# A change to a kernel

A Trainium2 kernel in Tile for eight cores. Each change is traced through the code before it is run; then its result is given, and at the end why.

## The reference

~~~python
import numpy as np
import jax
import jax.numpy as jnp
def _softmax(x, axis=-1):
    return jax.nn.softmax(x, axis=axis)
def _gelu(x):
    return jax.nn.gelu(x, approximate=True)
def _silu(x):
    return jax.nn.silu(x)
def _sigmoid(x):
    return jax.nn.sigmoid(x)
def _layernorm(x, axis=-1, eps=1e-05):
    m = jnp.mean(x, axis=axis, keepdims=True)
    v = jnp.var(x, axis=axis, keepdims=True)
    return (x - m) / jnp.sqrt(v + eps)
def _scatter_add(tgt, idx, src, axis=0):
    return tgt.at[idx].add(src)
def _segment_sum(src, seg, n):
    return jax.ops.segment_sum(src, seg, n)
kernel_name = 'mk_adj_seq_d2_adj_r2_e6bbbb'
def setup_float32(seed: int=0):
    np.random.seed(seed)
    _w = jnp.asarray
    def _rec_inputs():
        import jax
        import jax.numpy as jnp
        _gk = jax.random.key(0)
        x = -0.0005207 + 1.001 * jax.random.normal(jax.random.fold_in(_gk, 1), (128, 64, 128), jnp.float32)
        _a = jax.random.bernoulli(jax.random.fold_in(_gk, 2), 0.0625, (128, 64, 64))
        _a = jnp.logical_or(_a, jnp.swapaxes(_a, -1, -2))
        _a = jnp.logical_or(_a, jnp.eye(64, dtype=bool))
        _af = _a.astype(jnp.float32)
        _af = _af * jax.random.uniform(jax.random.fold_in(_gk, 3), (128, 64, 64), jnp.float32, 0.05, 0.000488281)
        adj = _af
        return (x, adj)
    x, adj = _rec_inputs()
    def _L0_gnn_setup():
        import jax, jax.numpy as jnp
        import numpy as np
        EPS = 0.001
        key = jax.random.key(0)
        k1, k2, k3, k4 = jax.random.split(key, 4)
        B, N, F = (8, 1024, 128)
        x = jax.random.normal(k1, (B, N, F), dtype=jnp.float32)
        a = jax.random.uniform(k2, (B, N, N), dtype=jnp.float32) / N
        W = jax.random.normal(k3, (F, F), dtype=jnp.float32) * (1.0 / np.sqrt(F))
        b = jnp.zeros((F,), dtype=jnp.float32)
        gamma = jnp.ones((F,), dtype=jnp.float32)
        beta = jnp.zeros((F,), dtype=jnp.float32)
        return {'x': x, 'a': a, 'W': W, 'b': b, 'gamma': gamma, 'beta': beta}
    _L0_gnn_all = _L0_gnn_setup()
    _L0_gnn_in = {k: v for k, v in _L0_gnn_all.items() if k in ('W', 'b', 'gamma', 'beta')}
    del _L0_gnn_all
    def _L1_gnn_setup():
        import jax, jax.numpy as jnp
        import numpy as np
        B, N, D, H = (32, 64, 128, 128)
        LN_EPS = 1e-05
        def _mlp(x, W1, b1, g, beta, W2, b2):
            h = x @ W1 + b1
            mu = jnp.mean(h, axis=-1, keepdims=True)
            var = jnp.var(h, axis=-1, keepdims=True)
            h = (h - mu) * jax.lax.rsqrt(var + LN_EPS) * g + beta
            h = jax.nn.gelu(h, approximate=False)
            return h @ W2 + b2
        key = jax.random.key(0)
        ks = jax.random.split(key, 10)
        s = lambda fan_in: 1.0 / np.sqrt(fan_in)
        return {'slots': jax.random.normal(ks[0], (B, N, D), dtype=jnp.float32), 'adjacency': jax.random.uniform(ks[1], (B, N, N), dtype=jnp.float32), 'We1': jax.random.uniform(ks[2], (2 * D, H), minval=-s(2 * D), maxval=s(2 * D), dtype=jnp.float32), 'be1': jnp.zeros((H,), jnp.float32), 'ge': jnp.ones((H,), jnp.float32), 'bge': jnp.zeros((H,), jnp.float32), 'We2': jax.random.uniform(ks[3], (H, D), minval=-s(H), maxval=s(H), dtype=jnp.float32), 'be2': jnp.zeros((D,), jnp.float32), 'Wn1': jax.random.uniform(ks[4], (2 * D, H), minval=-s(2 * D), maxval=s(2 * D), dtype=jnp.float32), 'bn1': jnp.zeros((H,), jnp.float32), 'gn': jnp.ones((H,), jnp.float32), 'bgn': jnp.zeros((H,), jnp.float32), 'Wn2': jax.random.uniform(ks[5], (H, D), minval=-s(H), maxval=s(H), dtype=jnp.float32), 'bn2': jnp.zeros((D,), jnp.float32)}
    _L1_gnn_all = _L1_gnn_setup()
    _L1_gnn_in = {k: v for k, v in _L1_gnn_all.items() if k in ('We1', 'be1', 'ge', 'bge', 'We2', 'be2', 'Wn1', 'bn1', 'gn', 'bgn', 'Wn2', 'bn2')}
    del _L1_gnn_all
    return {'x': x, 'adj': adj, 'L0_gnn_W': _L0_gnn_in['W'], 'L0_gnn_b': _L0_gnn_in['b'], 'L0_gnn_gamma': _L0_gnn_in['gamma'], 'L0_gnn_beta': _L0_gnn_in['beta'], 'L1_gnn_We1': _L1_gnn_in['We1'], 'L1_gnn_be1': _L1_gnn_in['be1'], 'L1_gnn_ge': _L1_gnn_in['ge'], 'L1_gnn_bge': _L1_gnn_in['bge'], 'L1_gnn_We2': _L1_gnn_in['We2'], 'L1_gnn_be2': _L1_gnn_in['be2'], 'L1_gnn_Wn1': _L1_gnn_in['Wn1'], 'L1_gnn_bn1': _L1_gnn_in['bn1'], 'L1_gnn_gn': _L1_gnn_in['gn'], 'L1_gnn_bgn': _L1_gnn_in['bgn'], 'L1_gnn_Wn2': _L1_gnn_in['Wn2'], 'L1_gnn_bn2': _L1_gnn_in['bn2']}
def reference_float32(x, adj, L0_gnn_W, L0_gnn_b, L0_gnn_gamma, L0_gnn_beta, L1_gnn_We1, L1_gnn_be1, L1_gnn_ge, L1_gnn_bge, L1_gnn_We2, L1_gnn_be2, L1_gnn_Wn1, L1_gnn_bn1, L1_gnn_gn, L1_gnn_bgn, L1_gnn_Wn2, L1_gnn_bn2):
    import jax
    import jax.numpy as jnp
    def _L0_gnn_ref(x, a, W, b, gamma, beta):
        import jax, jax.numpy as jnp
        import numpy as np
        EPS = 0.001
        h = jnp.einsum('bnm,bmf->bnf', a, x @ W) + b
        mu = jnp.mean(h, axis=1, keepdims=True)
        var = jnp.var(h, axis=1, keepdims=True)
        hn = (h - mu) * jax.lax.rsqrt(var + EPS) * gamma + beta
        s = hn * jax.nn.sigmoid(hn)
        return s + x
    def _L1_gnn_ref(slots, adjacency, We1, be1, ge, bge, We2, be2, Wn1, bn1, gn, bgn, Wn2, bn2):
        import jax, jax.numpy as jnp
        import numpy as np
        B, N, D, H = (32, 64, 128, 128)
        LN_EPS = 1e-05
        def _mlp(x, W1, b1, g, beta, W2, b2):
            h = x @ W1 + b1
            mu = jnp.mean(h, axis=-1, keepdims=True)
            var = jnp.var(h, axis=-1, keepdims=True)
            h = (h - mu) * jax.lax.rsqrt(var + LN_EPS) * g + beta
            h = jax.nn.gelu(h, approximate=False)
            return h @ W2 + b2
        b, n, d = slots.shape
        ei = jnp.broadcast_to(slots[:, :, None, :], (b, n, n, d))
        ej = jnp.broadcast_to(slots[:, None, :, :], (b, n, n, d))
        edge_feat = jnp.concatenate([ei, ej], axis=-1)
        edge_out = _mlp(edge_feat, We1, be1, ge, bge, We2, be2)
        mask = 1.0 - jnp.eye(n, dtype=slots.dtype)
        w = adjacency * mask
        messages = jnp.einsum('bij,bijd->bid', w, edge_out)
        node_input = jnp.concatenate([slots, messages], axis=-1)
        delta = _mlp(node_input, Wn1, bn1, gn, bgn, Wn2, bn2)
        return slots + delta
    x = _L0_gnn_ref(x, adj, L0_gnn_W, L0_gnn_b, L0_gnn_gamma, L0_gnn_beta)
    x = _L1_gnn_ref(x, adj, L1_gnn_We1, L1_gnn_be1, L1_gnn_ge, L1_gnn_bge, L1_gnn_We2, L1_gnn_be2, L1_gnn_Wn1, L1_gnn_bn1, L1_gnn_gn, L1_gnn_bgn, L1_gnn_Wn2, L1_gnn_bn2)
    return x
_drawn_inputs = setup_float32
def setup_float32(seed=0):
    import zlib
    import numpy as np
    out = dict(_drawn_inputs(seed))
    spreads = {'L0_gnn_b': (0.0, 0.8),
     'L0_gnn_gamma': (1.0, 0.2),
     'L0_gnn_beta': (0.0, 0.1),
     'L1_gnn_be1': (0.0, 0.8),
     'L1_gnn_ge': (1.0, 0.6),
     'L1_gnn_bge': (0.0, 0.8),
     'L1_gnn_be2': (0.0, 0.713),
     'L1_gnn_bn1': (0.0, 0.1),
     'L1_gnn_gn': (1.0, 0.2),
     'L1_gnn_bgn': (0.0, 0.27),
     'L1_gnn_bn2': (0.0, 0.1)}
    factors = {}
    for name, (base, spread) in spreads.items():
        noise = np.random.default_rng([zlib.crc32(name.encode()), seed]).standard_normal(out[name].shape)
        drawn = base * np.exp(spread * noise) if base else spread * noise
        out[name] = jnp.asarray(drawn.astype(out[name].dtype))
    for name, factor in factors.items():
        out[name] = (out[name] * factor).astype(out[name].dtype)
    return out
def setup_inputs():
    return {k: jnp.asarray(v).astype(jnp.bfloat16) for k, v in setup_float32(0).items()}
def reference(**inputs):
    out = reference_float32(**{k: v.astype(jnp.float32) for k, v in inputs.items()})
    return jax.tree.map(lambda v: v.astype(jnp.bfloat16), out)
~~~

## The kernel

This version passes the check below. Lines that stand in the diff are not repeated here, as marked.

~~~python
import concourse.tile as tile
import concourse.bass as bass
from concourse import mybir
BF = mybir.dt.bfloat16
F32 = mybir.dt.float32
I32 = mybir.dt.int32
# ... lines 7 to 13 stand in the diff
def kernel(tc, ins, outs):
    nc = tc.nc
    V, P, S_, T_, SY = nc.vector, nc.gpsimd, nc.scalar, nc.tensor, nc.sync
    from contextlib import ExitStack
    with ExitStack() as es:
        cp = es.enter_context(tc.sbuf_pool(name="cp", bufs=1))
        wk = es.enter_context(tc.sbuf_pool(name="wk", bufs=2))
        sm = es.enter_context(tc.sbuf_pool(name="sm", bufs=4))
        pm = es.enter_context(tc.psum_pool(name="pm", bufs=2))
        pa = es.enter_context(tc.psum_pool(name="pa", bufs=1))
        pw = es.enter_context(tc.psum_pool(name="pw", bufs=3))
        AD = cp.tile([128, NP, 2, 64], BF, name="AD")
        x2 = cp.tile([128, NP, 128], BF, name="x2")
        adv = ins["adj"].rearrange("(t g) n m -> (g n) t m", g=2)
        xv = ins["x"].rearrange("(t g) n k -> (g n) t k", g=2)
        def col(nm):
            return ins[nm].rearrange("(p o) -> p o", o=1)
        def row(nm):
            return ins[nm].rearrange("(o p) -> o p", o=1)
        W = cp.tile([128, 128], BF, name="W")
        We1 = cp.tile([128, 2, 128], BF, name="We1")
        cols = cp.tile([128, 8], BF, name="cols")
        cnames = ["L0_gnn_gamma", "L0_gnn_beta", "L1_gnn_be1", "L1_gnn_ge", "L1_gnn_gn", "L1_gnn_bgn", "L1_gnn_be2"]
        be1r = cp.tile([128, 128], BF, name="be1r")
        We2 = cp.tile([128, 128], BF, name="We2")
        Wn1 = cp.tile([128, 2, 128], BF, name="Wn1")
        Wn2 = cp.tile([128, 128], BF, name="Wn2")
        bn2r = cp.tile([128, 128], BF, name="bn2r")
        BN = cp.tile([128, 128], BF, name="BN")
# ... lines 43 to 126 stand in the diff
            ccol(SY, 5)
        x1T = cp.tile([128, NP, 128], BF, name="x1T")
        WS = cp.tile([128, NP, 128], BF, name="WS")
        BR = cp.tile([128, 128], BF, name="BR")
        W21 = cp.tile([128, 128], BF, name="W21")
        be2z = cp.tile([128, 128], BF, name="be2z")
        ones0 = cp.tile([128, 128], BF, name="ones0")
        e1 = cp.tile([128, 1], F32, name="e1")
        def L0(t0, t1):
            n = t1 - t0
            G = 2 * n
            if t0:
                P.tensor_copy(out=AD[:, t0:t1, 1, :], in_=AD[:, t0:t1, 0, :])
                yield
# ... lines 141 to 192 stand in the diff
        def nodeconsts():
            P.memset(be2z[:], 0.0)
            P.tensor_copy(out=be2z[:, 0:1], in_=cols[:, 6:7])
            P.memset(ones0[:], 0.0)
            P.memset(ones0[:, 0:1], 1.0)
            P.tensor_copy(out=e1[:], in_=ident[:, 1:2])
            P.tensor_copy(out=c32[:], in_=cols[:, 4:6])
            wt = pw.tile([128, 128], BF, name="wt", tag="w")
            T_.transpose(wt[:], We2[:], ident[:])
            we2T = cp.tile([128, 128], BF, name="we2T")
            V.tensor_copy(out=we2T[:], in_=wt[:])
            yield
            pp = pw.tile([128, 256], F32, name="pp", tag="w")
            T_.matmul(pp[:, 0:128], lhsT=we2T[:], rhs=Wn1[:, 1], start=True, stop=True)
            T_.matmul(pp[:, 128:256], lhsT=be2z[:], rhs=Wn1[:, 1], start=True, stop=False)
            T_.matmul(pp[:, 128:256], lhsT=ident[:], rhs=BN[:], start=False, stop=True)
            V.tensor_copy(out=W21[:], in_=pp[:, 0:128])
            V.tensor_copy(out=BR[:], in_=pp[:, 128:256])
            yield
        def wsrows(t0, t1):
            n = t1 - t0
            pp = pw.tile([128, 512], F32, name="pws", tag="w")
            T_.matmul(pp[:, 0:128 * n], lhsT=ones0[:], rhs=Wagg[:, t0:t1].rearrange("p t g b u -> p (t g b u)"), start=True, stop=True)
            V.tensor_scalar(out=WS[:, t0:t1].rearrange("p t n -> p (t n)"), in0=pp[:, 0:128 * n], scalar1=e1[:, 0:1], scalar2=None, op0=A.add)
            yield
        def L1a(t, eng):
            MV = MVb[t % NS]
# ... lines 220 to 225 stand in the diff
            eng.tensor_tensor(out=SQ[:], in0=QP[:], in1=QP[:], op=A.mult)
            QPm = wk.tile([128, 288], BF, name="QPm")
            P.memset(QPm[:, 256:288], 0.0)
            qm = QPm[:, 0:256].rearrange("p (g c) -> p g c", g=2)
            P.tensor_copy(out=qm[:, :, 32:96], in_=QP[:, 0:128].rearrange("p (g c) -> p g c", g=2))
            P.tensor_copy(out=bass.AP(qm.tensor, qm.offset, [list(qm.ap[0]), [128, 2], [96, 2], [1, 32]]),
                          in_=QP[:, 128:256].rearrange("p (g v c) -> p g v c", g=2, v=2))
# ... lines 233 to 274 stand in the diff
            D = Dm[t % 2]
            Rt, Rb = RR[t]
# ... lines 277 to 300 stand in the diff
        pts, Gs = {}, {}
        def smm(k):
            t, g, c = k // 8, (k // 4) % 2, k % 4
            pts[k] = pm.tile([128, 8, 128], F32, name="pt")
            for b in range(8):
                T_.matmul(pts[k][:, b], lhsT=Sb[t % NS][:, g, 8 * c + b], rhs=MVb[t % NS][:, 2 * g + c // 2], start=True, stop=True)
        def gelu(k):
            Gs[k] = wk.tile([128, 8, 128], BF, name="G", bufs=3)
            S_.activation(Gs[k][:], pts[k][:], AF.Gelu)
        def agg(k):
            t, g, c = k // 8, (k // 4) % 2, k % 4
            for b in range(8):
                i = 8 * c + b
                T_.matmul(ags[t][:, g * 64 + 2 * i:g * 64 + 2 * i + 2], lhsT=Gs[k][:, b], rhs=Wagg[:, t, g, i], start=True, stop=True)
        def node(t, cc, recv, every):
            aT = wk.tile([128, 128], BF, name="aT")
            V.tensor_copy(out=aT[:], in_=ags[t])
            yield
            H = AG[:, 2]
            T_.matmul(H, lhsT=x1T[:, t], rhs=Wn1[:, 0], start=True, stop=False)
            T_.matmul(H, lhsT=WS[:, t], rhs=BR[:], start=False, stop=False)
            T_.matmul(H, lhsT=aT[:], rhs=W21[:], start=False, stop=True)
            yield
            Hs = wk.tile([128, 128], F32, name="Hs")
            V.tensor_copy(out=Hs[:], in_=H)
            st = sm.tile([128, 6], F32, name="nst")
            V.bn_stats(out=st[:], in_=Hs[:])
            mv = sm.tile([128, 2], F32, name="nmv")
            V.bn_aggr(out=mv[:], in_=st[:])
            rs = sm.tile([128, 1], F32, name="nrs")
            V.tensor_scalar(out=rs[:], in0=mv[:, 1:2], scalar1=1e-5, scalar2=None, op0=A.add)
            P.tensor_tensor(out=rs[:], in0=rs[:], in1=mhalf[:, 0:1], op=A.pow)
            yield
            hn = wk.tile([128, 128], BF, name="nhn")
            V.tensor_scalar(out=hn[:], in0=Hs[:], scalar1=mv[:, 0:1], scalar2=rs[:, 0:1], op0=A.subtract, op1=A.mult)
            yield
            hT = AG[:, 3].bitcast(BF)[:, 0:128]
            T_.transpose(hT, hn[:], ident[:])
            yield
            gT = wk.tile([128, 128], BF, name="ngT")
            S_.activation(gT[:], hT, AF.Gelu, scale=c32[:, 0:1], bias=c32[:, 1:2])
            yield
            O = AG[:, 2]
            T_.matmul(O, lhsT=x1T[:, t], rhs=ident[:], start=True, stop=False)
            T_.matmul(O, lhsT=gT[:], rhs=Wn2[:], start=False, stop=True)
            yield
            V.tensor_tensor(out=mine[:, t], in0=O, in1=bn2r[:], op=A.add)
            cc.remote_dma_broadcast_einops(every[t][:], mine[:, t], remote_sem=recv[t], repeat="R p f -> S p R f")
            cc.wait_inc(recv[t], 16, acquire=[every[t][:]])
            yield
        def store(t):
            SY.dma_start(out=outs[0].rearrange("(r t g) n d -> t (g n) r d", r=8, t=8)[t], in_=every[t][:])
# ... lines 353 to 369 stand in the diff
            def chain(*gs):
# ... lines 371 to 383 stand in the diff
            with tc.manual_schedule():
                smm(0)
                for k in range(8 * NP):
                    t, c = k // 8, k % 8
                    for e in plan[t]:
                        if e[0] == c:
                            live.append(e)
                    if k + 1 < 8 * NP:
                        smm(k + 1)
                    gelu(k)
                    if k:
                        agg(k - 1)
                    nxt = []
                    for e in live:
                        alive = True
                        for _ in range(e[1]):
                            if next(e[2], "end") == "end":
                                alive = False
                                break
                        if alive:
                            nxt.append(e)
                    live = nxt
                agg(8 * NP - 1)
                for e in live:
                    for _ in e[2]:
                        pass
                for _ in nd(NP - 1):
                    pass
                for _ in chain(store(NP - 2), store(NP - 1)):
                    pass
~~~

## The check

Each version is built for the chip and then run in the instruction-level simulator with its race detector on. The run must end, and the outputs must be finite and agree with the reference within bounds. A version can fail by a data race, a semaphore race, a deadlock, NaN or inf, wrong values, a read of memory that it has not written, or a refusal by the build. The simulator fills memory that was never written with NaN and refuses most reads of bytes that still belong to an earlier tile. Tile gives a tile its slot at its first write; tiles of one tag take their slots in the order in which the code first writes them, while other ready work may be reordered; a deadlock over slots is found when the kernel is built.

## Change 1, to the kernel above

~~~diff
--- before.py
+++ after.py
@@ -7,7 +7,9 @@
 A = mybir.AluOpType
 AF = mybir.ActivationFunctionType
 NP = 8
-MAGIC = float(0x5F3759DF)
+MAGIC = float(0x5F1FFFF9)
+C1 = 0.703952253
+C0 = 0.703952253 * 2.38924456
 def input_shard_spec():
     sh = (("core_a", "core_b", "hbm"), None, None)
     return {"x": sh, "adj": sh}
@@ -43,84 +45,91 @@
         def ccol(eng, q):
             eng.dma_start(out=cols[:, q:q + 1], in_=col(cnames[q]))
         ident = cp.tile([128, 128], BF, name="ident")
-        V.memset(ident[:], 1.0)
-        P.affine_select(out=ident[:], in_=ident[:], compare_op=A.is_equal, fill=0.0, base=0, pattern=[[-1, 128]], channel_multiplier=1)
         warm = cp.tile([128, 1], F32, name="warm")
-        V.memset(warm[:], 0.0)
-        SY.dma_start(out=AD[:, 0:2, 0, :], in_=adv[:, 0:2])
-        S_.dma_start(out=AD[:, 0:2, 1, :], in_=adv[:, 0:2])
-        SY.dma_start(out=x2[:, 0:2], in_=xv[:, 0:2])
-        S_.dma_start(out=W[:], in_=ins["L0_gnn_W"][:, :])
-        SY.dma_start(out=We1[:], in_=ins["L1_gnn_We1"].rearrange("(a k) h -> k a h", a=2))
-        S_.activation(warm[:], warm[:], AF.Gelu)
-        ccol(S_, 0)
-        ccol(SY, 1)
-        SY.dma_start(out=be1r[:], in_=row("L1_gnn_be1").broadcast_to([128, 128]))
-        ccol(S_, 2)
-        ccol(S_, 3)
         AT2 = cp.tile([128, NP, 128], BF, name="AT2")
-        V.memset(AT2[:].rearrange("p a b -> p (a b)").bitcast(F32), 0.0)
         zt = cp.tile([128, 2048], BF, name="zt")
-        V.memset(zt[:].bitcast(F32), 0.0)
         Wagg = cp.tile([128, NP, 2, 32, 2], BF, name="Wagg")
-        P.memset(Wagg[:], 0.0)
-        half = cp.tile([128, 128], BF, name="half")
-        V.memset(half[:], 0.5)
-        V.memset(BN[:], 0.0)
+        half = cp.tile([128, 512], BF, name="half")
         eye = cp.tile([128, 64], BF, name="eye")
-        V.tensor_copy(out=eye[0:64], in_=ident[0:64, 0:64])
-        V.tensor_copy(out=eye[64:128], in_=ident[64:128, 64:128])
         wmask = cp.tile([128, 32], BF, name="wmask")
-        V.memset(wmask[:], 1.0)
-        P.affine_select(out=wmask[0:64], in_=wmask[0:64], compare_op=A.not_equal, fill=0.0, base=0, pattern=[[-2, 32]], channel_multiplier=1)
-        P.affine_select(out=wmask[64:128], in_=wmask[64:128], compare_op=A.not_equal, fill=0.0, base=-1, pattern=[[-2, 32]], channel_multiplier=1)
+        mhalf = cp.tile([128, 8], F32, name="mhalf")
         NS = 3
         Sb = [cp.tile([128, 2, 32, 128], BF, name=f"S{q}") for q in range(NS)]
         MVb = [cp.tile([128, 4, 128], BF, name=f"MV{q}") for q in range(NS)]
         Dm = [nc.dram_tensor(f"Dm{q}", [2, 2, 32, 32, 64], BF) for q in range(2)]
+        gamh = cp.tile([128, 1], F32, name="gamh")
+        beth = cp.tile([128, 1], F32, name="beth")
+        wsum = cp.tile([128, 2], F32, name="wsum")
+        Wc = cp.tile([128, 2, 128], BF, name="Wc")
+        be1h = cp.tile([128, 1], F32, name="be1h")
+        bmean = cp.tile([128, 1], F32, name="bmean")
+        dg = cp.tile([128, 128], BF, name="dg")
+        gef = cp.tile([128, 1], F32, name="gef")
+        c32 = cp.tile([128, 2], F32, name="c32")
         def sconst(q):
             if q:
                 SY.dma_start(out=Sb[q][96:128].rearrange("p a b c -> p (a b c)"), in_=Sb[0][96:128].rearrange("p a b c -> p (a b c)"))
             SY.dma_start(out=MVb[q][96:97], in_=ins["L1_gnn_bge"].rearrange("(a o p) -> a o p", a=1, o=1).broadcast_to([1, 4, 128]))
         def dzero(q):
             SY.dma_start(out=Dm[q][:].rearrange("g v a i j -> (g v a) (i j)"), in_=zt[:])
-        for q in range(NS):
-            P.memset(MVb[q][96:128], 0.0)
-        P.memset(Sb[0][96:128].rearrange("p a b c -> p (a b c)").bitcast(I32), 0x3F803F80)
-        dzero(0)
-        sconst(0)
-        SY.dma_start(out=AD[:, 2:, 0, :], in_=adv[:, 2:])
-        SY.dma_start(out=x2[:, 2:], in_=xv[:, 2:])
-        dzero(1)
-        sconst(1)
-        mhalf = cp.tile([128, 8], F32, name="mhalf")
-        V.memset(mhalf[:], -0.5)
-        gamh = cp.tile([128, 1], F32, name="gamh")
-        V.tensor_scalar(out=gamh[:], in0=cols[:, 0:1], scalar1=0.5, scalar2=None, op0=A.mult)
-        beth = cp.tile([128, 1], F32, name="beth")
-        V.tensor_scalar(out=beth[:], in0=cols[:, 1:2], scalar1=0.5, scalar2=None, op0=A.mult)
-        wsum = cp.tile([128, 2], F32, name="wsum")
-        V.tensor_reduce(out=wsum[:], in_=We1[:], op=A.add, axis=mybir.AxisListType.X)
-        V.tensor_scalar(out=wsum[:], in0=wsum[:], scalar1=1.0 / 128, scalar2=None, op0=A.mult)
-        Wc = cp.tile([128, 2, 128], BF, name="Wc")
-        for a in range(2):
-            V.tensor_scalar(out=Wc[:, a], in0=We1[:, a], scalar1=wsum[:, a:a + 1], scalar2=None, op0=A.subtract)
-        be1h = cp.tile([128, 1], F32, name="be1h")
-        bmean = cp.tile([128, 1], F32, name="bmean")
-        V.tensor_reduce(out=bmean[:], in_=be1r[:], op=A.add, axis=mybir.AxisListType.X)
-        V.scalar_tensor_tensor(out=be1h[:], in0=bmean[:], scalar=-1.0 / 128, in1=cols[:, 2:3], op0=A.mult, op1=A.add)
-        V.tensor_scalar(out=be1h[:], in0=be1h[:], scalar1=0.5, scalar2=None, op0=A.mult)
-        dg = cp.tile([128, 128], BF, name="dg")
-        gef = cp.tile([128, 1], F32, name="gef")
-        V.tensor_scalar(out=gef[:], in0=cols[:, 3:4], scalar1=8.0, scalar2=None, op0=A.mult)
-        V.tensor_scalar(out=dg[:], in0=ident[:], scalar1=gef[:, 0:1], scalar2=None, op0=A.mult)
-        c32 = cp.tile([128, 2], F32, name="c32")
+        def start():
+            SY.dma_start(out=AD[:, 0:1, 0, :], in_=adv[:, 0:1])
+            S_.dma_start(out=AD[:, 0:1, 1, :], in_=adv[:, 0:1])
+            SY.dma_start(out=x2[:, 0:1], in_=xv[:, 0:1])
+            S_.dma_start(out=W[:], in_=ins["L0_gnn_W"][:, :])
+            SY.dma_start(out=We1[:], in_=ins["L1_gnn_We1"].rearrange("(a k) h -> k a h", a=2))
+            ccol(S_, 0)
+            SY.dma_start(out=be1r[:], in_=row("L1_gnn_be1").broadcast_to([128, 128]))
+            ccol(S_, 1)
+            ccol(SY, 2)
+            ccol(S_, 3)
+            SY.dma_start(out=AD[:, 1:, 0, :], in_=adv[:, 1:])
+            SY.dma_start(out=x2[:, 1:], in_=xv[:, 1:])
+            V.memset(ident[:], 1.0)
+            V.memset(warm[:], 0.0)
+            V.memset(wmask[:], 1.0)
+            P.affine_select(out=ident[:], in_=ident[:], compare_op=A.is_equal, fill=0.0, base=0, pattern=[[-1, 128]], channel_multiplier=1)
+            S_.activation(warm[:], warm[:], AF.Gelu)
+            V.memset(AT2[:].rearrange("p a b -> p (a b)").bitcast(F32), 0.0)
+            V.memset(zt[:].bitcast(F32), 0.0)
+            V.memset(half[:], 0.5)
+            V.memset(mhalf[:], -0.5)
+            V.memset(BN[:], 0.0)
+            dzero(0)
+            P.affine_select(out=wmask[0:64], in_=wmask[0:64], compare_op=A.not_equal, fill=0.0, base=0, pattern=[[-2, 32]], channel_multiplier=1)
+            P.affine_select(out=wmask[64:128], in_=wmask[64:128], compare_op=A.not_equal, fill=0.0, base=-1, pattern=[[-2, 32]], channel_multiplier=1)
+            P.memset(Wagg[:].rearrange("p t g b u -> p (t g b u)").bitcast(I32), 0)
+            P.memset(MVb[0][96:128], 0.0)
+            sconst(0)
+            P.tensor_copy(out=eye[0:64], in_=ident[0:64, 0:64])
+            P.tensor_copy(out=eye[64:128], in_=ident[64:128, 64:128])
+            P.memset(Sb[0][96:128].rearrange("p a b c -> p (a b c)").bitcast(I32), 0x3F803F80)
+        def wconsts():
+            V.tensor_scalar(out=gamh[:], in0=cols[:, 0:1], scalar1=0.5, scalar2=None, op0=A.mult)
+            V.tensor_scalar(out=beth[:], in0=cols[:, 1:2], scalar1=0.5, scalar2=None, op0=A.mult)
+            V.tensor_reduce(out=wsum[:], in_=We1[:], op=A.add, axis=mybir.AxisListType.X)
+            yield
+            V.tensor_scalar(out=wsum[:], in0=wsum[:], scalar1=1.0 / 128, scalar2=None, op0=A.mult)
+            V.tensor_reduce(out=bmean[:], in_=be1r[:], op=A.add, axis=mybir.AxisListType.X)
+            yield
+            for a in range(2):
+                V.tensor_scalar(out=Wc[:, a], in0=We1[:, a], scalar1=wsum[:, a:a + 1], scalar2=None, op0=A.subtract)
+            V.scalar_tensor_tensor(out=be1h[:], in0=bmean[:], scalar=-1.0 / 128, in1=cols[:, 2:3], op0=A.mult, op1=A.add)
+            V.tensor_scalar(out=gef[:], in0=cols[:, 3:4], scalar1=8.0, scalar2=None, op0=A.mult)
+            yield
+            V.tensor_scalar(out=be1h[:], in0=be1h[:], scalar1=0.5, scalar2=None, op0=A.mult)
+            V.tensor_scalar(out=dg[:], in0=ident[:], scalar1=gef[:, 0:1], scalar2=None, op0=A.mult)
+            yield
         def late():
-            sconst(2)
+            for q in range(1, NS):
+                P.memset(MVb[q][96:128], 0.0)
+            dzero(1)
+            sconst(1)
             SY.dma_start(out=We2[:], in_=ins["L1_gnn_We2"][:, :])
             SY.dma_start(out=Wn1[:], in_=ins["L1_gnn_Wn1"].rearrange("(a k) h -> k a h", a=2))
             ccol(SY, 6)
             SY.dma_start(out=BN[1:2, :], in_=row("L1_gnn_bn1"))
+            sconst(2)
             SY.dma_start(out=Wn2[:], in_=ins["L1_gnn_Wn2"][:, :])
             SY.dma_start(out=bn2r[:], in_=row("L1_gnn_bn2").broadcast_to([128, 128]))
             ccol(SY, 4)
@@ -141,52 +150,69 @@
             td = pw.tile([128, 4, 128], BF, name="td", tag="w")
             for k in range(n):
                 T_.transpose(td[:, k], AD[:, t0 + k].rearrange("p d m -> p (d m)"), ident[:])
-            V.tensor_copy(out=AT2[0:64, t0:t1, 0:64], in_=td[0:64, 0:n, 0:64])
-            V.tensor_copy(out=AT2[64:128, t0:t1, 64:128], in_=td[64:128, 0:n, 64:128])
+            yield
+            if t0:
+                tds = wk.tile([128, 4, 128], BF, name="tds")
+                V.tensor_copy(out=tds[:, 0:n], in_=td[:, 0:n])
+                yield
+                src, eng = tds, P
+            else:
+                src, eng = td, V
+            eng.tensor_copy(out=AT2[0:64, t0:t1, 0:64], in_=src[0:64, 0:n, 0:64])
+            eng.tensor_copy(out=AT2[64:128, t0:t1, 64:128], in_=src[64:128, 0:n, 64:128])
             yield
             ax = pw.tile([128, 512], F32, name="ax", tag="w")
             for k in range(n):
                 T_.matmul(ax[:, k * 128:(k + 1) * 128], lhsT=x2[:, t0 + k], rhs=AT2[:, t0 + k], start=True, stop=True)
-            axs = wk.tile([128, 512], BF, name="axs")
-            V.tensor_copy(out=axs[:, 0:128 * n], in_=ax[:, 0:128 * n])
-            tdv = td[:].rearrange("p t (g b u) -> p (t g) b u", g=2, u=2)
+            tdv = src[:].rearrange("p t (g b u) -> p (t g) b u", g=2, u=2)
             wav = Wagg[:].rearrange("p t g b u -> p (t g) b u")
             for u in range(2):
                 ps = slice(64 * u, 64 * u + 64)
-                V.tensor_tensor(out=wav[ps, 2 * t0:2 * t1, :, u], in0=tdv[ps, 0:G, :, u],
-                                in1=wmask[ps].unsqueeze(1).broadcast_to([64, G, 32]), op=A.mult)
+                eng.tensor_tensor(out=wav[ps, 2 * t0:2 * t1, :, u], in0=tdv[ps, 0:G, :, u],
+                                  in1=wmask[ps].unsqueeze(1).broadcast_to([64, G, 32]), op=A.mult)
+            yield
+            axs = wk.tile([128, 512], BF, name="axs")
+            V.tensor_copy(out=axs[:, 0:128 * n], in_=ax[:, 0:128 * n])
             yield
             hT = pw.tile([128, 512], F32, name="hT", tag="w")
             T_.matmul(hT[:, 0:128 * n], lhsT=W[:], rhs=axs[:, 0:128 * n], start=True, stop=True)
+            yield
             st = sm.tile([128, 8, 6], F32, name="st")
             mv = sm.tile([128, 8, 2], F32, name="lmv")
             for g in range(G):
                 V.bn_stats(out=st[:, g], in_=hT[:, g * 64:(g + 1) * 64])
             for g in range(G):
                 V.bn_aggr(out=mv[:, g], in_=st[:, g])
-            yield
             s = sm.tile([128, 8], F32, name="ls")[:, 0:G]
             b = sm.tile([128, 8], F32, name="lb")[:, 0:G]
             V.tensor_scalar(out=s, in0=mv[:, 0:G, 1], scalar1=0.001, scalar2=None, op0=A.add)
+            yield
             P.tensor_tensor(out=s, in0=s, in1=mhalf[:, 0:G], op=A.pow)
-            yield
-            V.tensor_scalar(out=s, in0=s, scalar1=gamh[:, 0:1], scalar2=None, op0=A.mult)
+            eng.tensor_scalar(out=s, in0=s, scalar1=gamh[:, 0:1], scalar2=None, op0=A.mult)
+            yield
             V.scalar_tensor_tensor(out=b, in0=mv[:, 0:G, 0], scalar=-1.0, in1=s, op0=A.mult, op1=A.mult)
             V.tensor_scalar(out=b, in0=b, scalar1=beth[:, 0:1], scalar2=None, op0=A.add)
+            hq = wk.tile([128, 8, 64], F32, name="hq")
+            V.tensor_tensor(out=hq[:, 0:G], in0=hT[:, 0:128 * n].rearrange("p (g n) -> p g n", n=64),
+                            in1=s.unsqueeze(2).broadcast_to([128, G, 64]), op=A.mult)
             yield
             hn = wk.tile([128, 8, 64], BF, name="hn")
-            h3 = hT[:].rearrange("p (g n) -> p g n", n=64)
-            for g in range(G):
-                V.tensor_scalar(out=hn[:, g], in0=h3[:, g], scalar1=s[:, g:g + 1], scalar2=b[:, g:g + 1], op0=A.mult, op1=A.add)
-                if g % 2 == 1 and g < G - 1:
-                    yield
+            eng.tensor_tensor(out=hn[:, 0:G], in0=hq[:, 0:G], in1=b.unsqueeze(2).broadcast_to([128, G, 64]), op=A.add)
+            yield
+            if t0:
+                yield
             th = wk.tile([128, 8, 64], BF, name="th")
+            S_.activation(th[:, 0:G], hn[:, 0:G], AF.Tanh)
             xT = pw.tile([128, 4, 128], BF, name="xT", tag="w")
             for k in range(n):
                 T_.transpose(xT[:, k], x2[:, t0 + k], ident[:])
-            S_.activation(th[:, 0:G], hn[:, 0:G], AF.Tanh)
-            yield
-            V.scalar_tensor_tensor(out=th[:, 0:G], in0=th[:, 0:G], scalar=1.0, in1=hn[:, 0:G], op0=A.add, op1=A.mult)
+            yield
+            if t0:
+                P.tensor_tensor(out=th[:, 0:G], in0=th[:, 0:G], in1=hn[:, 0:G], op=A.mult)
+                P.tensor_tensor(out=th[:, 0:G], in0=th[:, 0:G], in1=hn[:, 0:G], op=A.add)
+                yield
+            else:
+                V.scalar_tensor_tensor(out=th[:, 0:G], in0=th[:, 0:G], scalar=1.0, in1=hn[:, 0:G], op0=A.add, op1=A.mult)
             V.tensor_tensor(out=x1T[:, t0:t1].rearrange("p t n -> p (t n)"), in0=th[:, 0:G].rearrange("p g n -> p (g n)"),
                             in1=xT[:, 0:n].rearrange("p t n -> p (t n)"), op=A.add)
             yield
@@ -220,6 +246,7 @@
             qp = pw.tile([128, 256], F32, name="qp", tag="w")
             T_.matmul(qp[:, 0:128], lhsT=Wc[:, 1], rhs=x1T[:, t], start=True, stop=True)
             T_.matmul(qp[:, 128:256], lhsT=Wc[:, 0], rhs=x1T[:, t], start=True, stop=True)
+            yield
             QP = wk.tile([128, 256], BF, name="QP")
             V.tensor_scalar(out=QP[:], in0=qp[:], scalar1=be1h[:, 0:1], scalar2=None, op0=A.add)
             SQ = wk.tile([128, 256], BF, name="SQ")
@@ -233,42 +260,44 @@
             yield
             Q, Pp = QP[:, 0:128], QP[:, 128:256]
             SQQ, SQP = SQ[:, 0:128], SQ[:, 128:256]
-            yield
             vv = pw.tile([128, 256], F32, name="vv", tag="w")
-            for o, (l, r, ls, rs) in enumerate([(Q, Pp, SQQ, SQP), (Pp, Q, SQP, SQQ)]):
-                d = vv[:, o * 128:(o + 1) * 128]
+            hf = half[:, 0:128]
+            dd = [vv[:, o * 128:(o + 1) * 128] for o in range(2)]
+            for d, l, r, ls, rs in [(dd[0], Q, Pp, SQQ, SQP), (dd[1], Pp, Q, SQP, SQQ)]:
                 T_.matmul(d, lhsT=l, rhs=r, start=True, stop=False)
-                T_.matmul(d, lhsT=ls, rhs=half[:], start=False, stop=False)
-                T_.matmul(d, lhsT=half[:], rhs=rs, start=False, stop=True)
+                T_.matmul(d, lhsT=ls, rhs=hf, start=False, stop=False)
+                T_.matmul(d, lhsT=hf, rhs=rs, start=False, stop=True)
+            yield
             VS = wk.tile([128, 128], F32, name="VS")
             for g in range(2):
                 ps = slice(64 * g, 64 * g + 64)
                 V.tensor_scalar(out=VS[ps].rearrange("p (o c) -> p o c", o=2), in0=vv[ps].rearrange("p (o c) -> p o c", o=2)[:, :, 64 * g:64 * g + 64],
                                 scalar1=0.0, scalar2=64e-5, op0=A.max, op1=A.add)
             yield
+            y = wk.tile([128, 128], I32, name="y")
+            u = wk.tile([128, 128], F32, name="u")
+            yf = y[:].bitcast(F32)
+            eng.tensor_scalar(out=y[:], in0=VS[:].bitcast(I32), scalar1=-0.5, scalar2=MAGIC, op0=A.mult, op1=A.add)
             mv = pw.tile([128, 4, 128], F32, name="mv", tag="w")
             for g in range(2):
                 for v in range(2):
                     o = g * 128 + 32 * v
                     T_.matmul(mv[:, 2 * g + v], lhsT=QPm[:, o:o + 128], rhs=dg[:], start=True, stop=True)
-            V.tensor_copy(out=MV[0:96], in_=mv[0:96])
-            y = wk.tile([128, 128], I32, name="y")
-            u = wk.tile([128, 128], F32, name="u")
-            z = wk.tile([128, 128], F32, name="z")
-            yf = y[:].bitcast(F32)
-            eng.tensor_scalar(out=y[:], in0=VS[:].bitcast(I32), scalar1=-0.5, scalar2=MAGIC, op0=A.mult, op1=A.add)
+            yield
             eng.tensor_tensor(out=u[:], in0=yf, in1=yf, op=A.mult)
+            V.tensor_copy(out=MV[0:96, 0:2], in_=mv[0:96, 0:2])
             eng.tensor_tensor(out=u[:], in0=u[:], in1=VS[:], op=A.mult)
-            eng.tensor_scalar(out=z[:], in0=u[:], scalar1=0.375, scalar2=-1.25, op0=A.mult, op1=A.add)
-            eng.tensor_tensor(out=z[:], in0=z[:], in1=u[:], op=A.mult)
-            eng.tensor_scalar(out=z[:], in0=z[:], scalar1=1.875, scalar2=None, op0=A.add)
+            V.tensor_copy(out=MV[0:96, 2:4], in_=mv[0:96, 2:4])
+            eng.tensor_scalar(out=u[:], in0=u[:], scalar1=-C1, scalar2=C0, op0=A.mult, op1=A.add)
             Rt = wk.tile([128, 64, 2], BF, name="Rt")
             Rb = wk.tile([128, 64], BF, name="Rb")
-            eng.tensor_tensor(out=Rb[:], in0=yf[:, 64:128], in1=z[:, 64:128], op=A.mult)
+            eng.tensor_tensor(out=Rb[:], in0=yf[:, 64:128], in1=u[:, 64:128], op=A.mult)
             eng.tensor_tensor(out=Rt[:], in0=yf[:, 0:64].unsqueeze(2).broadcast_to([128, 64, 2]),
-                              in1=z[:, 0:64].unsqueeze(2).broadcast_to([128, 64, 2]), op=A.mult)
+                              in1=u[:, 0:64].unsqueeze(2).broadcast_to([128, 64, 2]), op=A.mult)
             RR[t] = (Rt, Rb)
             yield
+            if eng is P:
+                yield
         RR = {}
         def L1b(t):
             S = Sb[t % NS]
@@ -277,24 +306,47 @@
             T = wk.tile([128, 64, 64], BF, name="T")
             for g in range(2):
                 for v in range(2):
-                    SY.dma_start(out=bass.AP(D[:].tensor, D[:].offset + g * 131072 + v * 65536, [[2048 + 64, 32], [1, 64]]),
-                                 in_=Rb[64 * g + 32 * v:64 * g + 32 * v + 32])
+                    if t or g or v:
+                        SY.dma_start(out=bass.AP(D[:].tensor, D[:].offset + g * 131072 + v * 65536, [[2048 + 64, 32], [1, 64]]),
+                                     in_=Rb[64 * g + 32 * v:64 * g + 32 * v + 32])
+            if t == 0:
+                for h in range(2):
+                    P.tensor_tensor(out=S[0:32, 0, 8 * h:8 * h + 8].rearrange("a b (u j) -> a (b u) j", u=2),
+                                    in0=ident[0:32, 16 * h:16 * h + 16].unsqueeze(2).broadcast_to([32, 16, 64]),
+                                    in1=Rb[0:32].unsqueeze(1).broadcast_to([32, 16, 64]), op=A.mult)
+            def put(v, g, h, n):
+                o = 32 - 32 * v
+                SY.dma_start(out=S[o:o + 64, g, 16 * v + 8 * h:16 * v + 8 * (h + n)].rearrange("p b c -> p (b c)"),
+                             in_=T[64 * g:64 * g + 64, 32 * v + 16 * h:32 * v + 16 * (h + n)].rearrange("p i j -> p (i j)"))
+            def bounce(w, gs):
+                SY.dma_start(out=S[64 * w:64 * w + 32, gs, 16 * w:16 * w + 16].rearrange("a g b c -> a g (b c)"),
+                             in_=D[gs, w].rearrange("g a i j -> a g (i j)"))
             for v in range(2):
                 for h in range(2):
                     i0 = 32 * v + 16 * h
                     V.tensor_tensor(out=T[:, i0:i0 + 16].rearrange("p i (j u) -> p i j u", u=2),
                                     in0=eye[:].rearrange("p (j u) -> p j u", u=2).unsqueeze(1).broadcast_to([128, 16, 32, 2]),
                                     in1=Rt[:, i0:i0 + 16].unsqueeze(2).broadcast_to([128, 16, 32, 2]), op=A.mult)
+                    if t == 0 and v == 0:
+                        put(0, 0, h, 1)
                     if h == 0:
                         yield
                 if v == 0:
-                    for w in range(2):
-                        SY.dma_start(out=S[64 * w:64 * w + 32, :, 16 * w:16 * w + 16].rearrange("a g b c -> a g (b c)"),
-                                     in_=D[:, w].rearrange("g a i j -> a g (i j)"))
-                o = 32 - 32 * v
-                for g in range(2):
-                    SY.dma_start(out=S[o:o + 64, g, 16 * v:16 * v + 16].rearrange("p b c -> p (b c)"),
-                                 in_=T[64 * g:64 * g + 64, 32 * v:32 * v + 32].rearrange("p i j -> p (i j)"))
+                    if t:
+                        put(0, 0, 0, 2)
+                        put(0, 1, 0, 2)
+                        yield
+                        bounce(0, slice(0, 2))
+                        bounce(1, slice(0, 2))
+                    else:
+                        yield
+                        bounce(1, slice(0, 2))
+                else:
+                    put(1, 0, 0, 2)
+                    if t == 0:
+                        put(0, 1, 0, 2)
+                        bounce(0, slice(1, 2))
+                    put(1, 1, 0, 2)
                 yield
         AG = pa.tile([128, 4, 128], F32, name="AG")
         ags = {t: AG[:, t % 2] for t in range(NP)}
@@ -353,17 +405,26 @@
             yield
         mine = cp.tile([128, NP, 128], BF, name="mine")
         every = [cp.tile([128, 8, 128], BF, name=f"every{t}") for t in range(NP)]
-        for _ in L0(0, 1):
-            pass
-        for _ in L1a(0, V):
-            pass
-        for _ in L0(1, 2):
-            pass
-        for _ in L1b(0):
-            pass
-        late()
-        for _ in L1a(1, P):
-            pass
+        def run(g):
+            for _ in g:
+                pass
+        def weave(a, *bs):
+            for _ in a:
+                for b in bs:
+                    next(b, None)
+                yield
+        with tc.manual_schedule():
+            start()
+            wc = wconsts()
+            run(weave(L0(0, 1), wc))
+            run(wc)
+            l0b = L0(1, 4)
+            run(weave(L1a(0, V), l0b))
+            run(weave(L1b(0), l0b, l0b))
+            late()
+            run(l0b)
+            l1 = L1a(1, P)
+            run(l1)
         with tc.collective(replica_groups=[list(range(8))], shared_outs=[e[:] for e in every], sems=NP) as cc:
             def nd(t):
                 return node(t, cc, cc.sems, every)
@@ -371,13 +432,13 @@
                 for g in gs:
                     yield from g
             plan = {t: [] for t in range(NP + 1)}
-            plan[0] = [(0, 1, L1b(1)), (0, 2, L0(2, 4)), (2, 1, nodeconsts()), (4, 1, wsrows(0, 4)), (5, 1, chain(L1a(2, P), L1b(2)))]
-            plan[1] = [(1, 1, nd(0)), (0, 2, L0(4, 6)), (3, 1, chain(L1a(3, P), L1b(3)))]
-            plan[2] = [(1, 1, nd(1)), (0, 2, L0(6, 8)), (2, 1, chain(L1a(4, P), L1b(4))), (6, 1, wsrows(4, 8))]
+            plan[0] = [(0, 1, L1b(1)), (1, 1, chain(L1a(2, P), L1b(2))), (2, 1, nodeconsts()), (3, 1, chain(L0(4, 6), wsrows(4, 6))), (5, 1, wsrows(0, 4))]
+            plan[1] = [(1, 1, nd(0)), (4, 1, chain(L1a(3, P), L1b(3)))]
+            plan[2] = [(1, 1, nd(1)), (3, 1, chain(L1a(4, P), L1b(4))), (2, 1, chain(L0(6, 8), wsrows(6, 8)))]
             for t in range(3, NP):
                 plan[t].append((1, 1, nd(t - 1)))
                 if t + 2 < NP:
-                    plan[t].append((0, 1, chain(L1a(t + 2, P), L1b(t + 2))))
+                    plan[t].append((3, 1, chain(L1a(t + 2, P), L1b(t + 2))))
             for t in range(2, NP):
                 plan[t].append((7, 1, store(t - 2)))
             live = []
~~~

### Trace

1. Hunks in order.
   - Constants: `MAGIC` becomes 0x5F1FFFF9; `C1` and `C0` are new.
   - Setup: constants move into `start()`, `wconsts()` and `late()`. The first input loads shrink from two pairs to one, `half` widens to 512, and `Wagg` is zeroed as I32.
   - `L0`: new tiles `tds` and `hq`, some work moved to P for `t0 > 0`, more yields. PSUM tag "w" is still used by `td`, `ax`, `hT` and `xT`.
   - `L1a`: yields moved, one refinement step in place of the longer polynomial, `z` dropped, the MV copy split.
   - `L1b`: `put` and `bounce` helpers, and for t=0 a direct P write into `S[0:32, 0, 0:16]`.
   - Preamble: placed under `manual_schedule` with `weave`; `plan` is shifted.

2. Initialisation. Does every moved constant get written before its first read?
   - `ident`, `wmask`, `AT2`, `zt`, `half`, `mhalf`, `Wagg`, `eye` and `Sb[0][96:128]` are all in `start()`, ahead of `L0(0, 1)`.
   - `wconsts` step 1 writes `gamh` and `beth` beside L0's first step; they are read at the pow step, L0's seventh. Its four steps finish inside `run(weave(L0(0, 1), wc))`, so `Wc`, `be1h` and `dg` precede `L1a(0, V)`.
   - `late()` clears `MVb[1]` and `MVb[2]` before `sconst(1)` and `sconst(2)`. Both copy `Sb[0][96:128]`, written in `start()`. `dzero(1)` precedes L1b(1). `c32` and `be2z` read columns 4 to 6 in `nodeconsts`, after `late()`. All written in time.

3. Input slices. `AD[:, 0:1]` fills both duplicates for pair 0, and `AD[:, 1:, 0, :]` fills one for the rest. `L0(1, 4)`, `L0(4, 6)` and `L0(6, 8)` all have `t0` nonzero, so P copies the second duplicate. Pairs 0 to 7 are covered exactly once.

4. Engine legality in L0. Does P touch PSUM? For `t0 > 0`, V copies `tds[:, 0:n]` from `td`, and `src, eng = tds, P`; `hn` reads `hq` and `b`, which are SBUF; the gated multiplies read `th` and `hn`. V makes `hq` from `hT` (PSUM) and `s` (SBUF), one PSUM input. `xT` is added by V. The Trainium skill bars GpSimd from PSUM, and no P line here names it. With n=3, G=6: `tds` is read over 0:3 and 0:6 groups, only written parts.

5. L0 arithmetic. `hq + b` equals h·s + b. For `t0 > 0`, th·hn then + hn gives (1+th)·hn, as on the V path. In-place operands cover identical elements. Only an additional bf16 rounding differs.

6. Inverse root. Is one step enough? It forms u = y²x, then −0.70395u + 0.70395·2.38924, times y. That is y·0.70395·(2.38924 − xy²), the tuned one-step form paired with this magic constant, with a relative error near 7e-4. The bits handled in fp32 lose up to about 64 units of some 2^23 per octave, near 1e-5. The outputs `Rt` and `Rb` are bf16, whose step is coarser.

7. L1b at t=0. Does S get every element?
   - Blocks 0–15 need partitions 0–31 (bounce 0) and 32–95 (put with v=0); blocks 16–31 need 0–63 (put with v=1) and 64–95 (bounce 1).
   - `put(0, 0, h, 1)` for h=0,1 moves `T[0:64, 16h:16h+16]` to blocks 8h..8h+7: 16·64 = 8·128 elements. `put(0, 1, 0, 2)`, `put(1, 0, 0, 2)` and `put(1, 1, 0, 2)` follow.
   - `bounce(1, slice(0, 2))` gives both g; `bounce(0, slice(1, 2))` gives g=1.
   - g=0 of bounce 0 is the P product: block 8h+b', half u, is row i = 16h+2b'+u, and `ident[a, i]·Rb[a, j]` equals the diagonal layout the DRAM path wrote. The skipped DRAM write is D[0,0], which no t=0 bounce reads.
   Complete.

8. L1b at t>0: `put(0,0)`, `put(0,1)`, a yield, both bounces, then the v=1 puts. The Rb writes into `D` precede the bounces by two steps in code order, on the same `D` handle that both sides name. Full coverage again.

9. Is S ready before `smm` in the emitted order? L1a with P has 7 steps, L1b 5.
   - L1b(1): k=0..4; `smm(8)` is emitted at k=7.
   - Chain t=2: k=1..12; `smm(16)` at k=15.
   - Chain t=3: k=12..23. `smm(24)` is emitted at k=23 before step 12 runs. Does it read what step 12 writes? Step 12 issues `put(1, ...)`, blocks 16–31; `smm(24)` and `smm(25)` use blocks 0–15, finished at step 10 (k=21). Block 16 is first read by `smm(26)`, emitted at k=25.
   - Later t+2: from 8t+3 to 8t+14, `smm` at 8t+15. Clean.

10. Are overwrites early? MVb and Sb rotate over 3. Chain 3 writes MV[0] at step 6, k=17; the last t=0 smm is emitted at k=6. Chain 4 writes slot 1 from k=24; `smm(15)` is at k=14. No live slot is touched.

11. x1T availability. l0b receives 6 steps from L1a(0, V) and 10 from L1b(0), and has 15, so pairs 1–3 are done. `L0(4, 6)` starts at k=3 and writes x1T at its fifteenth step, k=17; L1a(4) reads at k=19. `L0(6, 8)` spans k=18..32; L1a(6) reads at k=35. `wsrows(0, 4)` at k=5 follows `ones0` at k=2; node(0) starts at k=9. `wsrows(4, 6)` and `wsrows(6, 8)` come with k far below nodes 4 and 6.

12. Slot deadlock on tag "w" with 3 buffers. For `t0 > 0`, L0 holds one at a time, since `td` ends at the `tds` copy; L0(0,1) holds `td` and `ax`. L1a holds one. `nodeconsts` and `wsrows` release before their yield. At k=5: `mv`, possibly an L0 tile, and `pws` make three. `hT` lives k=9..12, and L0 runs ahead of L1a(3) in `live`, so its release precedes that `qp`. For L0(6,8), `hT` lives k=24..27 and `xT` k=30..32, with fewer than three later allocations in between. No cycle appears.

13. PSUM and SBUF budgets: `pm` 4 banks, `pa` 1, `pw` 3: 8, unchanged. Added SBUF is about 4 KiB (hq), 2 KiB (tds), 768 B (half), less 1 KiB (z): small growth.

14. Weighing. No printed line leads to a fault. The riskiest new access is P's direct write of `S[0:32, 0, 0:16]` with the matching D block omitted; it is closed by `if t or g or v:` together with `bounce(0, slice(1, 2))`. The next riskiest is `smm(24)` at k=23, closed by its using blocks 0–7 only. What remains is the hand order under `manual_schedule`, whose slots were counted without a cycle. The forecast is a pass.

Verdict before the run: it passes the check (chance of passing: 82 in 100).

### Result

The version passed the check.

## Why change 1 passed

A near version gave wrong values:

~~~text
AssertionError: relative error 2.296300e-02 > 2e-2
assert 0.022963003130387856 < 0.02
~~~

From that version to this one:

~~~diff
--- before.py
+++ after.py
@@ -97,9 +97,9 @@
             V.memset(BN[:], 0.0)
             dzero(0)
-            sconst(0)
             P.affine_select(out=wmask[0:64], in_=wmask[0:64], compare_op=A.not_equal, fill=0.0, base=0, pattern=[[-2, 32]], channel_multiplier=1)
             P.affine_select(out=wmask[64:128], in_=wmask[64:128], compare_op=A.not_equal, fill=0.0, base=-1, pattern=[[-2, 32]], channel_multiplier=1)
             P.memset(Wagg[:].rearrange("p t g b u -> p (t g b u)").bitcast(I32), 0)
             P.memset(MVb[0][96:128], 0.0)
+            sconst(0)
             P.tensor_copy(out=eye[0:64], in_=ident[0:64, 0:64])
             P.tensor_copy(out=eye[64:128], in_=ident[64:128, 64:128])
~~~

The place that could most easily break is row 96 of `MVb[0]`. `start()` writes it twice: `P.memset(MVb[0][96:128], 0.0)`, then the DMA in `sconst(0)` that puts `L1_gnn_bge` into `MVb[q][96:97]`. The two writes overlap and take effect in code order, so the later one decides. `Sb[0][96:128]` holds ones (0x3F80 is bf16 1.0), so `smm` adds row 96 to every edge before the Gelu. Afterwards `L1a` rewrites only `MV[0:96]`, so the row is set once and serves every pair of its slot.

In the near version `sconst(0)` stands above the memset. The memset then clears the bias, and with `NS = 3` pairs 0, 3 and 6 lose it: three of the eight. Everything stays finite, which agrees with "relative error 2.296300e-02 > 2e-2". The message names no tensor, but the moved call is the whole difference. The kernel before the change was protected by the loop `for q in range(NS): P.memset(MVb[q][96:128], 0.0)` standing ahead of `sconst(0)`. For slots 1 and 2, `late()` keeps that order. The rule, that the last write in code order remains, holds here because Tile tracks overlapping writes to one tile in code order and adds the wait between them.

On a chip. No chip run of this version is shown, and a pass in the simulator leaves that open.

The trace in hindsight. The forecast was right. Step 2 came nearest to the deciding place: it placed the `MVb[1]` and `MVb[2]` clears before their `sconst` calls, but never set the `MVb[0]` memset against `sconst(0)`, the pair on which the near version fails. Its question was only whether bytes are written before the first read; which write comes last was not asked for slot 0.

Step 2 is also false in "they are read at the pow step, L0's seventh": that holds for `gamh`, while `beth` is read in the eighth, after one more `yield`. The conclusion there stands.

These counts hold: 7, 5 and 15 steps, smm(24) at k=23, 8 banks. The pass settles for the simulator the one-step root's accuracy, tag "w" and the direct write into `S[0:32, 0, ...]`.

To carry over. When initialisation is regrouped, check for each tile with two overlapping setup writes that the clear still stands before the load it must not erase, slot by slot, beyond checking that the bytes are written before they are read.
